# A change to a kernel

A Trainium2 kernel in Tile. Each change is traced through the code before it is run; then its result is given, and at the end why.

## The inputs

From the reference program:

~~~python
kernel_name = 'mk_cond_seq_d1_seqx_r2_a9e13e'
_drawn_inputs = setup_inputs
def setup_inputs(seed: int=0):
    np.random.seed(seed)
    _w = jnp.asarray
    def _rec_inputs():
        import jax
        import jax.numpy as jnp
        _rk = jax.random.key(seed)
        x = 7.22e-05 + 1 * jax.random.normal(jax.random.fold_in(_rk, 1), (2, 2048, 512), jnp.float32)
        _lenS = 2048 - jax.random.randint(jax.random.fold_in(_rk, 7), (2,), 0, max(1, 2048 // 4) + 1, jnp.int32)
        _lenS2 = 2048 - jax.random.randint(jax.random.fold_in(_rk, 8), (2,), 0, max(1, 2048 // 4) + 1, jnp.int32)
        cond_1024 = 0.0061147 + 1.02565 * jax.random.normal(jax.random.fold_in(_rk, 11), (2, 512), jnp.float32)
        return (x, cond_1024)
    x, cond_1024 = _rec_inputs()
    def _L0_cond_setup():
        import jax, jax.numpy as jnp
        import numpy as np
        DIM = 512
        FF_MULT = 2
        EPS = 1e-06
        def _ln(x):
            mu = jnp.mean(x, axis=-1, keepdims=True)
            var = jnp.mean(jnp.square(x - mu), axis=-1, keepdims=True)
            return (x - mu) * jax.lax.rsqrt(var + EPS)
        key = jax.random.key(seed)
        ks = jax.random.split(key, 12)
        b, n, d = (4, 1024, DIM)
        h = FF_MULT * d
        s = lambda fan_in: 1.0 / np.sqrt(fan_in)
        return {'x': jax.random.normal(ks[0], (b, n, d), jnp.float32), 't': jax.random.normal(ks[1], (b, d), jnp.float32), 'ada_w': jax.random.normal(ks[2], (d, 6 * d), jnp.float32) * s(d), 'ada_b': jnp.zeros((6 * d,), jnp.float32), 'ssm_w1': jax.random.normal(ks[3], (d, d), jnp.float32) * s(d), 'ssm_b1': jnp.zeros((d,), jnp.float32), 'ssm_w2': jax.random.normal(ks[4], (d, d), jnp.float32) * s(d), 'ssm_b2': jnp.zeros((d,), jnp.float32), 'ff_w1': jax.random.normal(ks[5], (d, h), jnp.float32) * s(d), 'ff_b1': jnp.zeros((h,), jnp.float32), 'ff_w2': jax.random.normal(ks[6], (h, d), jnp.float32) * s(h), 'ff_b2': jnp.zeros((d,), jnp.float32)}
    _L0_cond_all = _L0_cond_setup()
    _L0_cond_in = {k: v for k, v in _L0_cond_all.items() if k in ('ada_w', 'ada_b', 'ssm_w1', 'ssm_b1', 'ssm_w2', 'ssm_b2', 'ff_w1', 'ff_b1', 'ff_w2', 'ff_b2')}
    del _L0_cond_all
    return {'x': x, 'cond_1024': cond_1024, 'L0_cond_ada_w': _L0_cond_in['ada_w'], 'L0_cond_ada_b': _L0_cond_in['ada_b'], 'L0_cond_ssm_w1': _L0_cond_in['ssm_w1'], 'L0_cond_ssm_b1': _L0_cond_in['ssm_b1'], 'L0_cond_ssm_w2': _L0_cond_in['ssm_w2'], 'L0_cond_ssm_b2': _L0_cond_in['ssm_b2'], 'L0_cond_ff_w1': _L0_cond_in['ff_w1'], 'L0_cond_ff_b1': _L0_cond_in['ff_b1'], 'L0_cond_ff_w2': _L0_cond_in['ff_w2'], 'L0_cond_ff_b2': _L0_cond_in['ff_b2']}
def setup_inputs(seed=0):
    import zlib
    import numpy as np
    out = dict(_drawn_inputs(seed))
    spreads = {'L0_cond_ada_b': (0.0, 0.1),
     'L0_cond_ssm_b1': (0.0, 0.1),
     'L0_cond_ssm_b2': (0.0, 0.1),
     'L0_cond_ff_b1': (0.0, 0.1),
     'L0_cond_ff_b2': (0.0, 0.1)}
    factors = {}
    for name, (base, spread) in spreads.items():
        noise = np.random.default_rng([zlib.crc32(name.encode()), seed]).standard_normal(out[name].shape)
        drawn = base * np.exp(spread * noise) if base else spread * noise
        out[name] = jnp.asarray(drawn.astype(out[name].dtype))
    for name, factor in factors.items():
        out[name] = (out[name] * factor).astype(out[name].dtype)
    return out
~~~

## The kernel

This version passes the check below.

~~~python
from contextlib import ExitStack
import concourse.bass as bass
import concourse.tile as tile
from concourse import mybir
from concourse._compat import with_exitstack
from concourse.masks import make_identity
F32 = mybir.dt.float32
AF = mybir.ActivationFunctionType
ALU = mybir.AluOpType
EPS = 1e-06
@with_exitstack
def kernel_body(
    ctx: ExitStack,
    tc: tile.TileContext,
    x: bass.AP,
    cond: bass.AP,
    ada_w: bass.AP,
    ada_b: bass.AP,
    w1: bass.AP,
    b1: bass.AP,
    w2: bass.AP,
    b2: bass.AP,
    fw1: bass.AP,
    fb1: bass.AP,
    fw2: bass.AP,
    fb2: bass.AP,
    out: bass.AP,
):
    nc = tc.nc
    P = 128
    B, N, D = x.shape
    H = fw1.shape[1]
    KD = D // P
    KH = H // P
    C = 4
    TB = C * P
    NBLK = B * N // TB
    PER_B = N // TB
    NADA = ada_w.shape[1] // D
    const = ctx.enter_context(tc.tile_pool(name="const", bufs=1))
    adap = ctx.enter_context(tc.tile_pool(name="ada", bufs=4))
    xp = ctx.enter_context(tc.tile_pool(name="x", bufs=4))
    work = ctx.enter_context(tc.tile_pool(name="work", bufs=1))
    small = ctx.enter_context(tc.tile_pool(name="small", bufs=3))
    ps_t = ctx.enter_context(tc.tile_pool(name="ps_t", bufs=2, space=bass.MemoryType.PSUM))
    ps_h = ctx.enter_context(tc.tile_pool(name="ps_h", bufs=3, space=bass.MemoryType.PSUM))
    ps_o = ctx.enter_context(tc.tile_pool(name="ps_o", bufs=3, space=bass.MemoryType.PSUM))
    x_blk = x.flatten_outer_dims().rearrange("(i p c) d -> i p c d", p=P, c=C)
    out_blk = out.flatten_outer_dims().rearrange("(i p c) d -> i p c d", p=P, c=C)
    R_COND, R_ADA = 0, B * KD
    R_B1 = R_ADA + NADA * KD
    R_FB1 = R_B1 + KD
    ROWS = R_FB1 + KH
    rows = const.tile([ROWS, P], F32, tag="rows", name="rows")
    nc.sync.dma_start(out=rows[R_COND:R_ADA, :], in_=cond.rearrange("b (k p) -> (b k) p", p=P))
    nc.sync.dma_start(out=rows[R_ADA:R_B1, :], in_=ada_b.rearrange("(k p) -> k p", p=P))
    nc.sync.dma_start(out=rows[R_B1:R_FB1, :], in_=b1.rearrange("(k p) -> k p", p=P))
    nc.sync.dma_start(out=rows[R_FB1:ROWS, :], in_=fb1.rearrange("(k p) -> k p", p=P))
    xs = {}
    def load_x(i):
        xs[i] = xp.tile([P, C, D], F32, tag="x", name=f"x_{i}")
        nc.sync.dma_start(out=xs[i], in_=x_blk[i])
    ada = {}
    def load_ada(g):
        ada[g] = adap.tile([P, KD, D], F32, tag="ada", name=f"ada_{g}")
        nc.sync.dma_start(
            out=ada[g], in_=ada_w[:, g * D : (g + 1) * D].rearrange("(k p) n -> p k n", p=P)
        )
    def load_w(name, w):
        t = const.tile([P, w.shape[0] // P, w.shape[1]], F32, tag=name, name=name)
        nc.sync.dma_start(out=t, in_=w.rearrange("(k p) n -> p k n", p=P))
        return t
    def load_row(name, row):
        t = const.tile([P, D], F32, tag=name, name=name)
        nc.sync.dma_start(out=t, in_=row.unsqueeze(0).to_broadcast([P, D]))
        return t
    load_x(0)
    load_ada(0)
    load_ada(1)
    w1_sb = load_w("w1", w1)
    load_ada(2)
    gb_bc = {2: load_row("gb_msa", ada_b[2 * D : 3 * D])}
    w2_sb = load_w("w2", w2)
    b2_bc = load_row("b2_bc", b2)
    load_x(1)
    load_ada(3)
    fw1_sb = load_w("fw1", fw1)
    load_ada(4)
    load_ada(5)
    gb_bc[5] = load_row("gb_mlp", ada_b[5 * D : 6 * D])
    fw2_sb = load_w("fw2", fw2)
    fb2_bc = load_row("fb2_bc", fb2)
    load_x(2)
    ident = const.tile([P, P], F32, tag="ident", name="ident")
    make_identity(nc, ident)
    colsT = const.tile([P, ROWS], F32, tag="colsT", name="colsT")
    pt = ps_t.tile([P, 512], F32, tag="t", name="rowsT")
    nc.tensor.transpose(pt[:, :ROWS], rows, ident[:ROWS, :ROWS])
    nc.vector.tensor_copy(colsT, pt[:, :ROWS])
    b1T = colsT[:, R_B1:R_FB1]
    fb1T = colsT[:, R_FB1:ROWS]
    siluT = const.tile([P, KD, B], F32, tag="siluT", name="siluT")
    nc.scalar.activation(
        siluT.rearrange("p k b -> p b k"),
        colsT[:, R_COND:R_ADA].rearrange("p (b k) -> p b k", b=B),
        AF.Silu,
    )
    silu_bc = const.tile([P, KD * B, P], F32, tag="silu_bc", name="silu_bc")
    nc.vector.tensor_copy(
        silu_bc,
        siluT.rearrange("p k b -> p (k b)").unsqueeze(2).to_broadcast([P, KD * B, P]),
    )
    def modulation(g0):
        m = const.tile([P, 2 * KD, B], F32, tag=f"mod_{g0}", name=f"mod_{g0}")
        pm = ps_t.tile([P, 512], F32, tag="t", name=f"pmod_{g0}")
        pv = pm[:, : 2 * KD * B].rearrange("p (j b) -> p j b", b=B)
        for j in range(2 * KD):
            g, n = g0 + j // KD, j % KD
            for k in range(KD):
                nc.tensor.matmul(
                    pv[:, j, :],
                    ada[g][:, k, n * P : (n + 1) * P],
                    siluT[:, k, :],
                    start=(k == 0),
                    stop=(k == KD - 1),
                )
        bias = colsT[:, R_ADA + g0 * KD : R_ADA + (g0 + 2) * KD]
        nc.vector.tensor_tensor(
            m, pv, bias.unsqueeze(2).to_broadcast([P, 2 * KD, B]), ALU.add
        )
        nc.vector.tensor_scalar(m[:, KD:, :], m[:, KD:, :], 1.0, None, ALU.add)
        return m
    def gates(g):
        found = []
        for b in range(B):
            pg = ps_o.tile([P, D], F32, tag="o", name=f"pgate_{g}_{b}")
            for k in range(KD):
                nc.tensor.matmul(
                    pg, silu_bc[:, k * B + b, :], ada[g][:, k, :], start=(k == 0), stop=(k == KD - 1)
                )
            t = const.tile([P, D], F32, tag=f"gate_{g}_{b}", name=f"gate_{g}_{b}")
            nc.vector.tensor_tensor(t, pg, gb_bc[g], ALU.add)
            found.append(t)
        return found
    def norm(i, which):
        xt = xs[i]
        st = small.tile([P, C, nc.vector.BN_STATS_DIM], F32, tag="st", name=f"st{which}_{i}")
        mv = small.tile([P, C, nc.vector.BN_AGGR_DIM], F32, tag="mv", name=f"mv{which}_{i}")
        for c in range(C):
            nc.vector.bn_stats(st[:, c, :], xt[:, c, :])
            nc.vector.bn_aggr(mv[:, c, :], st[:, c, :])
        ve = small.tile([P, C], F32, tag="ve", name=f"ve{which}_{i}")
        nc.vector.tensor_scalar(ve, mv[:, :, 1], EPS, None, ALU.add)
        sd = small.tile([P, C], F32, tag="sd", name=f"sd{which}_{i}")
        nc.scalar.activation(sd, ve, AF.Sqrt)
        r = small.tile([P, C], F32, tag="r", name=f"r{which}_{i}")
        nc.vector.reciprocal(r, sd)
        e = small.tile([P, C], F32, tag="e", name=f"e{which}_{i}")
        nc.vector.tensor_tensor(e, r, r, ALU.mult)
        nc.vector.tensor_tensor(e, e, ve, ALU.mult)
        nc.vector.tensor_scalar(e, e, -0.5, 1.5, ALU.mult, ALU.add)
        rstd = small.tile([P, C], F32, tag="rstd", name=f"rstd{which}_{i}")
        nc.vector.tensor_tensor(rstd, r, e, ALU.mult)
        xn = work.tile([P, C, D], F32, tag="xn", name=f"xn{which}_{i}", bufs=2)
        for c in range(C):
            nc.vector.tensor_scalar(
                xn[:, c, :], xt[:, c, :], mv[:, c, 0:1], rstd[:, c : c + 1], ALU.subtract, ALU.mult
            )
        return xn
    def modulated(i, which, xn, mod):
        b = i // PER_B
        nT = work.tile([P, KD, TB], F32, tag=f"nT{which}", name=f"nT{which}_{i}")
        for k in range(KD):
            pt = ps_t.tile([P, TB], F32, tag="t", name=f"pt{which}_{i}_{k}")
            for c in range(C):
                nc.tensor.transpose(
                    pt[:, c * P : (c + 1) * P], xn[:, c, k * P : (k + 1) * P], ident
                )
            shift, scale = mod[:, k, b : b + 1], mod[:, KD + k, b : b + 1]
            if k % 2 == 0:
                nc.vector.tensor_scalar(nT[:, k, :], pt, scale, shift, ALU.mult, ALU.add)
            else:
                nc.scalar.activation(nT[:, k, :], pt, AF.Identity, bias=shift, scale=scale)
        return nT
    def hidden(i, which, nT, w, bT, func):
        K = w.shape[2] // P
        hT = work.tile([P, K, TB], F32, tag=f"hT{which}", name=f"hT{which}_{i}")
        for m in range(K):
            ph = ps_h.tile([P, TB], F32, tag="h", name=f"ph{which}_{i}_{m}")
            for k in range(KD):
                nc.tensor.matmul(
                    ph, w[:, k, m * P : (m + 1) * P], nT[:, k, :], start=(k == 0), stop=(k == KD - 1)
                )
            nc.scalar.activation(hT[:, m, :], ph, func, bias=bT[:, m : m + 1])
        return hT
    def residual(i, which, hT, w, b_bc, gate, slots, add):
        K = w.shape[1]
        for c in slots:
            po = ps_o.tile([P, D], F32, tag="o", name=f"po{which}_{i}_{c}")
            for k in range(K):
                nc.tensor.matmul(
                    po, hT[:, k, c * P : (c + 1) * P], w[:, k, :], start=(k == 0), stop=(k == K - 1)
                )
            t = work.tile([P, D], F32, tag="res", name=f"res{which}_{i}_{c}", bufs=3)
            nc.vector.tensor_tensor(t, po, b_bc, ALU.add)
            nc.gpsimd.tensor_tensor(t, t, gate[i // PER_B], ALU.mult)
            add.tensor_tensor(xs[i][:, c, :], xs[i][:, c, :], t, ALU.add)
    def store(i, half):
        s = slice(half * C // 2, (half + 1) * C // 2)
        nc.sync.dma_start(out=out_blk[i][:, s, :], in_=xs[i][:, s, :])
    mod_msa = modulation(0)
    n1 = modulated(0, 1, norm(0, 1), mod_msa)
    n2 = mod_mlp = gate_msa = gate_mlp = None
    for i in range(-1, NBLK):
        nxt, h1 = i + 1 < NBLK, None
        if i >= 0 and i + 3 < NBLK:
            load_x(i + 3)
        if nxt:
            h1 = hidden(i + 1, 1, n1, w1_sb, b1T, AF.Gelu)
        if gate_msa is None:
            gate_msa = gates(2)
        if i >= 0:
            h2 = hidden(i, 2, n2, fw1_sb, fb1T, AF.Gelu_apprx_tanh)
        if nxt:
            residual(i + 1, 1, h1, w2_sb, b2_bc, gate_msa, range(C), nc.vector)
            xn2 = norm(i + 1, 2)
        if i + 2 < NBLK:
            xn1 = norm(i + 2, 1)
        if mod_mlp is None:
            mod_mlp = modulation(3)
            gate_mlp = gates(5)
        if i >= 0:
            residual(i, 2, h2, fw2_sb, fb2_bc, gate_mlp, range(C // 2), nc.gpsimd)
            store(i, 0)
        if i + 2 < NBLK:
            n1 = modulated(i + 2, 1, xn1, mod_msa)
        if i >= 0:
            residual(i, 2, h2, fw2_sb, fb2_bc, gate_mlp, range(C // 2, C), nc.gpsimd)
            store(i, 1)
        if nxt:
            n2 = modulated(i + 1, 2, xn2, mod_mlp)
_INS = [
    "x",
    "cond_1024",
    "L0_cond_ada_w",
    "L0_cond_ada_b",
    "L0_cond_ssm_w1",
    "L0_cond_ssm_b1",
    "L0_cond_ssm_w2",
    "L0_cond_ssm_b2",
    "L0_cond_ff_w1",
    "L0_cond_ff_b1",
    "L0_cond_ff_w2",
    "L0_cond_ff_b2",
]
_OUTS = [((2, 2048, 512), "float32")]
def kernel(**inputs):
    import numpy as _np
    import concourse.bacc as _bacc
    import concourse.tile as _tile
    from concourse import mybir as _mybir
    from concourse.bass_utils import run_bass_kernel_spmd as _run
    nc = _bacc.Bacc("TRN2", target_bir_lowering=False, num_devices=1)
    arrays, args = {}, []
    for name in _INS:
        a = _np.ascontiguousarray(inputs[name])
        arrays[f"in_{name}_dram"] = a
        args.append(
            nc.dram_tensor(
                f"in_{name}_dram", a.shape, _mybir.dt.from_np(a.dtype), kind="ExternalInput"
            ).ap()
        )
    for i, (shape, dtype) in enumerate(_OUTS):
        dt = _mybir.dt.from_np(_np.dtype(dtype))
        args.append(nc.dram_tensor(f"out_{i}_dram", shape, dt, kind="ExternalOutput").ap())
    with _tile.TileContext(nc) as tc:
        kernel_body(tc, *args)
    r = _run(nc, [arrays], core_ids=[0])
    got = tuple(r.results[0][f"out_{i}_dram"] for i in range(len(_OUTS)))
    return got[0]
~~~

## The check

Each version is built for the chip and then run in the instruction-level simulator with its race detector on. The run must end, and the outputs must be finite and agree with the reference within bounds. A version can fail by a data race, a semaphore race, a deadlock, NaN or inf, wrong values, a read of memory that it has not written, or a refusal by the build. The simulator fills memory that was never written with NaN and refuses most reads of bytes that still belong to an earlier tile. Tile gives a tile its slot at its first write; tiles of one tag take their slots in the order in which the code first writes them, while other ready work may be reordered; a deadlock over slots is found when the kernel is built.

## Change 1, to the kernel above

~~~diff
--- before.py
+++ after.py
@@ -34,17 +34,18 @@
     KH = H // P
     C = 4
     TB = C * P
+    HT = TB // 2
     NBLK = B * N // TB
     PER_B = N // TB
     NADA = ada_w.shape[1] // D
     const = ctx.enter_context(tc.tile_pool(name="const", bufs=1))
-    adap = ctx.enter_context(tc.tile_pool(name="ada", bufs=4))
-    xp = ctx.enter_context(tc.tile_pool(name="x", bufs=4))
+    big = ctx.enter_context(tc.tile_pool(name="big", bufs=8))
+    sums = ctx.enter_context(tc.tile_pool(name="sums", bufs=5))
     work = ctx.enter_context(tc.tile_pool(name="work", bufs=1))
     small = ctx.enter_context(tc.tile_pool(name="small", bufs=3))
     ps_t = ctx.enter_context(tc.tile_pool(name="ps_t", bufs=2, space=bass.MemoryType.PSUM))
-    ps_h = ctx.enter_context(tc.tile_pool(name="ps_h", bufs=3, space=bass.MemoryType.PSUM))
-    ps_o = ctx.enter_context(tc.tile_pool(name="ps_o", bufs=3, space=bass.MemoryType.PSUM))
+    ps_g = ctx.enter_context(tc.tile_pool(name="ps_g", bufs=2, space=bass.MemoryType.PSUM))
+    ctx.enter_context(tc.manual_schedule(engines={mybir.EngineType.PE}))
     x_blk = x.flatten_outer_dims().rearrange("(i p c) d -> i p c d", p=P, c=C)
     out_blk = out.flatten_outer_dims().rearrange("(i p c) d -> i p c d", p=P, c=C)
     R_COND, R_ADA = 0, B * KD
@@ -56,22 +57,24 @@
     nc.sync.dma_start(out=rows[R_ADA:R_B1, :], in_=ada_b.rearrange("(k p) -> k p", p=P))
     nc.sync.dma_start(out=rows[R_B1:R_FB1, :], in_=b1.rearrange("(k p) -> k p", p=P))
     nc.sync.dma_start(out=rows[R_FB1:ROWS, :], in_=fb1.rearrange("(k p) -> k p", p=P))
+    def big_tile(name):
+        return big.tile([P, KD, D], F32, tag="big", name=name)
     xs = {}
     def load_x(i):
-        xs[i] = xp.tile([P, C, D], F32, tag="x", name=f"x_{i}")
+        xs[i] = big_tile(f"x_{i}")
         nc.sync.dma_start(out=xs[i], in_=x_blk[i])
     ada = {}
     def load_ada(g):
-        ada[g] = adap.tile([P, KD, D], F32, tag="ada", name=f"ada_{g}")
+        ada[g] = big_tile(f"ada_{g}")
         nc.sync.dma_start(
             out=ada[g], in_=ada_w[:, g * D : (g + 1) * D].rearrange("(k p) n -> p k n", p=P)
         )
-    def load_w(name, w):
-        t = const.tile([P, w.shape[0] // P, w.shape[1]], F32, tag=name, name=name)
+    def load_w(name, w, t=None):
+        if t is None:
+            t = const.tile([P, w.shape[0] // P, w.shape[1]], F32, tag=name, name=name)
         nc.sync.dma_start(out=t, in_=w.rearrange("(k p) n -> p k n", p=P))
         return t
-    def load_row(name, row):
-        t = const.tile([P, D], F32, tag=name, name=name)
+    def load_row(t, row):
         nc.sync.dma_start(out=t, in_=row.unsqueeze(0).to_broadcast([P, D]))
         return t
     load_x(0)
@@ -79,18 +82,17 @@
     load_ada(1)
     w1_sb = load_w("w1", w1)
     load_ada(2)
-    gb_bc = {2: load_row("gb_msa", ada_b[2 * D : 3 * D])}
+    brows = big_tile("brows")
+    gb_bc = {2: load_row(brows[:, 0, :], ada_b[2 * D : 3 * D])}
     w2_sb = load_w("w2", w2)
-    b2_bc = load_row("b2_bc", b2)
+    b2_bc = load_row(brows[:, 1, :], b2)
     load_x(1)
     load_ada(3)
     fw1_sb = load_w("fw1", fw1)
     load_ada(4)
-    load_ada(5)
-    gb_bc[5] = load_row("gb_mlp", ada_b[5 * D : 6 * D])
+    gb_bc[5] = load_row(brows[:, 2, :], ada_b[5 * D : 6 * D])
     fw2_sb = load_w("fw2", fw2)
-    fb2_bc = load_row("fb2_bc", fb2)
-    load_x(2)
+    fb2_bc = load_row(brows[:, 3, :], fb2)
     ident = const.tile([P, P], F32, tag="ident", name="ident")
     make_identity(nc, ident)
     colsT = const.tile([P, ROWS], F32, tag="colsT", name="colsT")
@@ -105,7 +107,7 @@
         colsT[:, R_COND:R_ADA].rearrange("p (b k) -> p b k", b=B),
         AF.Silu,
     )
-    silu_bc = const.tile([P, KD * B, P], F32, tag="silu_bc", name="silu_bc")
+    silu_bc = sums.tile([P, KD * B, P], F32, tag="s", name="silu_bc")
     nc.vector.tensor_copy(
         silu_bc,
         siluT.rearrange("p k b -> p (k b)").unsqueeze(2).to_broadcast([P, KD * B, P]),
@@ -133,15 +135,81 @@
     def gates(g):
         found = []
         for b in range(B):
-            pg = ps_o.tile([P, D], F32, tag="o", name=f"pgate_{g}_{b}")
+            pg = ps_g.tile([P, D], F32, tag="x", name=f"pgate_{g}_{b}")
             for k in range(KD):
                 nc.tensor.matmul(
                     pg, silu_bc[:, k * B + b, :], ada[g][:, k, :], start=(k == 0), stop=(k == KD - 1)
                 )
-            t = const.tile([P, D], F32, tag=f"gate_{g}_{b}", name=f"gate_{g}_{b}")
+            t = work.tile([P, D], F32, tag="gate", name=f"gate_{g}_{b}", bufs=3)
             nc.vector.tensor_tensor(t, pg, gb_bc[g], ALU.add)
             found.append(t)
         return found
+    def quarters(lo, hi, a, b):
+        return {"11": lo[:, :, a], "12": hi[:, :, a], "21": lo[:, :, b], "22": hi[:, :, b]}
+    def sums_of_first(q, s, eng, eng2=None):
+        eng2 = eng2 or eng
+        eng.tensor_tensor(s[1], q["11"], q["21"], ALU.subtract)
+        eng.tensor_tensor(q["21"], q["21"], q["22"], ALU.add)
+        eng2.tensor_tensor(s[0], q["21"], q["11"], ALU.subtract)
+        eng2.tensor_tensor(s[2], q["12"], s[0], ALU.subtract)
+    def sums_of_second(q, s, eng, eng2=None):
+        eng2 = eng2 or eng
+        eng.tensor_tensor(s[1], q["22"], q["12"], ALU.subtract)
+        eng.tensor_tensor(q["12"], q["12"], q["11"], ALU.subtract)
+        eng2.tensor_tensor(s[0], q["22"], q["12"], ALU.subtract)
+        eng2.tensor_tensor(s[2], q["21"], s[0], ALU.subtract)
+    def first_operands(q, s):
+        return {"P1": q["11"], "P2": q["12"], "P3": s[2], "P4": q["22"], "P5": q["21"], "P6": s[0], "P7": s[1]}
+    def second_operands(q, s):
+        return {"P1": q["11"], "P2": q["21"], "P3": q["22"], "P4": s[2], "P5": q["12"], "P6": s[0], "P7": s[1]}
+    def weight_of_first(name, w_sb):
+        K, M = w_sb.shape[1], w_sb.shape[2]
+        s = const.tile([P, 3, K // 2, M // 2], F32, tag=f"{name}_s", name=f"{name}_s")
+        lo, hi = w_sb[:, : K // 2, :], w_sb[:, K // 2 :, :]
+        q = quarters(lo, hi, slice(0, M // 2), slice(M // 2, M))
+        s = [s[:, j] for j in range(3)]
+        sums_of_first(q, s, nc.vector)
+        return first_operands(q, s)
+    w2_s, fw2_s = [
+        const.tile([P, 3, w.shape[0] // P // 2, D // 2], F32, tag=f"{n}_s", name=f"{n}_s")
+        for n, w in (("w2", w2), ("fw2", fw2))
+    ]
+    def weight_of_second(w_sb, s, gate, eng):
+        K = w_sb.shape[1]
+        for k in range(K):
+            eng.tensor_tensor(w_sb[:, k, :], w_sb[:, k, :], gate, ALU.mult)
+        lo, hi = w_sb[:, : K // 2, :], w_sb[:, K // 2 :, :]
+        q = {
+            "11": lo[:, :, : D // 2],
+            "12": lo[:, :, D // 2 :],
+            "21": hi[:, :, : D // 2],
+            "22": hi[:, :, D // 2 :],
+        }
+        s = [s[:, j] for j in range(3)]
+        sums_of_second(q, s, eng)
+        return second_operands(q, s)
+    ORDER = ("P1", "P2", "P6", "P5", "P7", "P3", "P4")
+    BANK = {"P1": "y", "P6": "y", "P7": "y", "P4": "y", "P2": "x", "P5": "v", "P3": "v"}
+    def group(name, kdim, lhs, rhs, after):
+        ps = {}
+        for p in ORDER:
+            b = BANK[p]
+            fresh = b not in ps
+            if fresh:
+                ps[b] = ps_g.tile([P, 2, HT], F32, tag=b, name=f"p{b}_{name}")
+            for j in range(2):
+                for k in range(kdim):
+                    nc.tensor.matmul(
+                        ps[b][:, j, :],
+                        lhs(p, j, k),
+                        rhs(p, j, k),
+                        start=(fresh and j == 0 and k == 0),
+                        stop=(p in ("P2", "P3", "P4") and k == kdim - 1),
+                        skip_group_check=True,
+                    )
+            after(p, ps)
+    def tmp(name):
+        return work.tile([P, 2, HT], F32, tag="tmp", name=name, bufs=4)
     def norm(i, which):
         xt = xs[i]
         st = small.tile([P, C, nc.vector.BN_STATS_DIM], F32, tag="st", name=f"st{which}_{i}")
@@ -161,81 +229,183 @@
         nc.vector.tensor_scalar(e, e, -0.5, 1.5, ALU.mult, ALU.add)
         rstd = small.tile([P, C], F32, tag="rstd", name=f"rstd{which}_{i}")
         nc.vector.tensor_tensor(rstd, r, e, ALU.mult)
-        xn = work.tile([P, C, D], F32, tag="xn", name=f"xn{which}_{i}", bufs=2)
+        xn = []
         for c in range(C):
+            t = work.tile([P, D], F32, tag="xn", name=f"xn{which}_{i}_{c}", bufs=4)
             nc.vector.tensor_scalar(
-                xn[:, c, :], xt[:, c, :], mv[:, c, 0:1], rstd[:, c : c + 1], ALU.subtract, ALU.mult
+                t, xt[:, c, :], mv[:, c, 0:1], rstd[:, c : c + 1], ALU.subtract, ALU.mult
             )
+            xn.append(t)
         return xn
     def modulated(i, which, xn, mod):
         b = i // PER_B
-        nT = work.tile([P, KD, TB], F32, tag=f"nT{which}", name=f"nT{which}_{i}")
+        nT = big_tile(f"nT{which}_{i}")
         for k in range(KD):
             pt = ps_t.tile([P, TB], F32, tag="t", name=f"pt{which}_{i}_{k}")
             for c in range(C):
                 nc.tensor.transpose(
-                    pt[:, c * P : (c + 1) * P], xn[:, c, k * P : (k + 1) * P], ident
+                    pt[:, c * P : (c + 1) * P], xn[c][:, k * P : (k + 1) * P], ident
                 )
             shift, scale = mod[:, k, b : b + 1], mod[:, KD + k, b : b + 1]
             if k % 2 == 0:
                 nc.vector.tensor_scalar(nT[:, k, :], pt, scale, shift, ALU.mult, ALU.add)
             else:
                 nc.scalar.activation(nT[:, k, :], pt, AF.Identity, bias=shift, scale=scale)
-        return nT
-    def hidden(i, which, nT, w, bT, func):
-        K = w.shape[2] // P
-        hT = work.tile([P, K, TB], F32, tag=f"hT{which}", name=f"hT{which}_{i}")
-        for m in range(K):
-            ph = ps_h.tile([P, TB], F32, tag="h", name=f"ph{which}_{i}_{m}")
-            for k in range(KD):
-                nc.tensor.matmul(
-                    ph, w[:, k, m * P : (m + 1) * P], nT[:, k, :], start=(k == 0), stop=(k == KD - 1)
-                )
-            nc.scalar.activation(hT[:, m, :], ph, func, bias=bT[:, m : m + 1])
-        return hT
-    def residual(i, which, hT, w, b_bc, gate, slots, add):
-        K = w.shape[1]
-        for c in slots:
-            po = ps_o.tile([P, D], F32, tag="o", name=f"po{which}_{i}_{c}")
-            for k in range(K):
-                nc.tensor.matmul(
-                    po, hT[:, k, c * P : (c + 1) * P], w[:, k, :], start=(k == 0), stop=(k == K - 1)
-                )
-            t = work.tile([P, D], F32, tag="res", name=f"res{which}_{i}_{c}", bufs=3)
-            nc.vector.tensor_tensor(t, po, b_bc, ALU.add)
-            nc.gpsimd.tensor_tensor(t, t, gate[i // PER_B], ALU.mult)
-            add.tensor_tensor(xs[i][:, c, :], xs[i][:, c, :], t, ALU.add)
+        s = sums.tile([P, 3, KD // 2, HT], F32, tag="s", name=f"nS{which}_{i}")
+        s = [s[:, j] for j in range(3)]
+        lo, hi = nT[:, : KD // 2, :], nT[:, KD // 2 :, :]
+        q = {"11": lo[:, :, :HT], "12": lo[:, :, HT:], "21": hi[:, :, :HT], "22": hi[:, :, HT:]}
+        sums_of_second(q, s, nc.gpsimd)
+        return second_operands(q, s)
+    def hidden(i, which, rhs, wops, bT, func, lo, hi, g):
+        m0 = 2 * g
+        half = bT.shape[1] // 2
+        tmps = {}
+        name = f"h{which}_{i}_{g}"
+        def bias(r):
+            cols = bT[:, r * half + m0 : r * half + m0 + 2]
+            return cols.unsqueeze(2).to_broadcast([P, 2, HT])
+        def act(dst, r, src, col):
+            nc.scalar.activation(dst[:, m0 : m0 + 2, col * HT : (col + 1) * HT], src, func)
+        def after(p, ps):
+            if p == "P1":
+                tmps["s1"] = tmp(f"s1{name}")
+                nc.vector.tensor_tensor(tmps["s1"], ps["y"], bias(0), ALU.add)
+            elif p == "P2":
+                nc.vector.tensor_tensor(tmps["s1"], ps["x"], tmps["s1"], ALU.add)
+                act(lo, 0, tmps["s1"], 0)
+            elif p == "P6":
+                tmps["u2"] = tmp(f"u2{name}")
+                nc.vector.tensor_tensor(tmps["u2"], ps["y"], bias(0), ALU.add)
+            elif p == "P5":
+                tmps["s5"] = tmp(f"s5{name}")
+                nc.vector.tensor_tensor(tmps["s5"], ps["v"], bias(1), ALU.add)
+            elif p == "P7":
+                nc.vector.tensor_tensor(tmps["s5"], ps["y"], tmps["s5"], ALU.add)
+                act(hi, 1, tmps["s5"], 1)
+            elif p == "P3":
+                nc.vector.tensor_tensor(tmps["u2"], ps["v"], tmps["u2"], ALU.add)
+                act(lo, 0, tmps["u2"], 1)
+            else:
+                for j in range(2):
+                    nc.scalar.activation(
+                        hi[:, m0 + j, :HT], ps["y"][:, j, :], func, bias=bT[:, half + m0 + j : half + m0 + j + 1]
+                    )
+        group(
+            name,
+            KD // 2,
+            lambda p, j, k: wops[p][:, k, (m0 + j) * P : (m0 + j + 1) * P],
+            lambda p, j, k: rhs[p][:, k, :],
+            after,
+        )
+    def add_bias(i, gb):
+        for c in range(C):
+            nc.gpsimd.tensor_tensor(xs[i][:, c, :], xs[i][:, c, :], gb, ALU.add)
+    def residual(i, which, hops, wops, kdim):
+        xt = xs[i]
+        F = D // 2
+        q = {
+            "11": xt[:, 0:2, :F],
+            "12": xt[:, 0:2, F:],
+            "21": xt[:, 2:4, :F],
+            "22": xt[:, 2:4, F:],
+        }
+        name = f"o{which}_{i}"
+        add = lambda o, a, b: nc.vector.tensor_tensor(o, a, b, ALU.add)
+        def after(p, ps):
+            if p == "P1":
+                add(q["11"], ps["y"], q["11"])
+            elif p == "P2":
+                add(q["11"], ps["x"], q["11"])
+            elif p == "P6":
+                add(q["12"], ps["y"], q["12"])
+            elif p == "P5":
+                add(q["22"], ps["v"], q["22"])
+            elif p == "P7":
+                add(q["22"], ps["y"], q["22"])
+            elif p == "P3":
+                add(q["12"], ps["v"], q["12"])
+            else:
+                add(q["21"], ps["y"], q["21"])
+        group(
+            name,
+            kdim,
+            lambda p, j, k: hops(p, j, k),
+            lambda p, j, k: wops[p][:, k, :],
+            after,
+        )
     def store(i, half):
         s = slice(half * C // 2, (half + 1) * C // 2)
         nc.sync.dma_start(out=out_blk[i][:, s, :], in_=xs[i][:, s, :])
+    def first_ops(i):
+        hA = big_tile(f"hA_{i}")
+        lo, hi = hA[:, : KD // 2, :], hA[:, KD // 2 :, :]
+        hidden(i, 1, n1, w1_ops, b1T, AF.Gelu, lo, hi, 0)
+        s = sums.tile([P, 3, KD // 2, HT], F32, tag="s", name=f"hSA_{i}")
+        s = [s[:, j] for j in range(3)]
+        q = quarters(lo, hi, slice(0, HT), slice(HT, TB))
+        sums_of_first(q, s, nc.gpsimd)
+        ops = first_operands(q, s)
+        return lambda p, j, k: ops[p][:, k, j * P : (j + 1) * P]
+    def second_ops(i):
+        lo, hi = big_tile(f"hClo_{i}"), big_tile(f"hChi_{i}")
+        parts = []
+        for g in range(KH // 4):
+            hidden(i, 2, n2, fw1_ops, fb1T, AF.Gelu_apprx_tanh, lo, hi, g)
+            s = sums.tile([P, 3, 2, HT], F32, tag="s", name=f"hSC_{i}_{g}")
+            s = [s[:, j] for j in range(3)]
+            q = quarters(lo[:, 2 * g : 2 * g + 2, :], hi[:, 2 * g : 2 * g + 2, :], slice(0, HT), slice(HT, TB))
+            sums_of_first(q, s, nc.gpsimd)
+            parts.append(first_operands(q, s))
+        return lambda p, j, k: parts[k // 2][p][:, k % 2, j * P : (j + 1) * P]
+    def gate_bias(gate, row, name):
+        t = work.tile([P, D], F32, tag="gb", name=name, bufs=2)
+        if row.space == bass.MemoryType.DRAM:
+            row = load_row(t, row)
+        nc.gpsimd.tensor_tensor(t, gate, row, ALU.mult)
+        return t
+    w1_ops = weight_of_first("w1", w1_sb)
     mod_msa = modulation(0)
     n1 = modulated(0, 1, norm(0, 1), mod_msa)
     n2 = mod_mlp = gate_msa = gate_mlp = None
+    w2_ops = fw2_ops = fw1_ops = gb2 = gfb2 = None
     for i in range(-1, NBLK):
-        nxt, h1 = i + 1 < NBLK, None
-        if i >= 0 and i + 3 < NBLK:
-            load_x(i + 3)
+        nxt, h1, h2 = i + 1 < NBLK, None, None
         if nxt:
-            h1 = hidden(i + 1, 1, n1, w1_sb, b1T, AF.Gelu)
+            h1 = first_ops(i + 1)
+        if i >= 0:
+            h2 = second_ops(i)
         if gate_msa is None:
             gate_msa = gates(2)
-        if i >= 0:
-            h2 = hidden(i, 2, n2, fw1_sb, fb1T, AF.Gelu_apprx_tanh)
+            load_ada(5)
         if nxt:
-            residual(i + 1, 1, h1, w2_sb, b2_bc, gate_msa, range(C), nc.vector)
+            b = (i + 1) // PER_B
+            if (i + 1) % PER_B == 0:
+                if b:
+                    load_w("w2", w2, w2_sb)
+                w2_ops = weight_of_second(w2_sb, w2_s, gate_msa[b], nc.gpsimd)
+                gb2 = gate_bias(gate_msa[b], b2 if b else b2_bc, f"gb2_{b}")
+            add_bias(i + 1, gb2)
+            residual(i + 1, 1, h1, w2_ops, KD // 2)
             xn2 = norm(i + 1, 2)
         if i + 2 < NBLK:
-            xn1 = norm(i + 2, 1)
+            if i >= 0:
+                load_x(i + 2)
+            n1 = modulated(i + 2, 1, norm(i + 2, 1), mod_msa)
         if mod_mlp is None:
+            fw1_ops = weight_of_first("fw1", fw1_sb)
             mod_mlp = modulation(3)
             gate_mlp = gates(5)
         if i >= 0:
-            residual(i, 2, h2, fw2_sb, fb2_bc, gate_mlp, range(C // 2), nc.gpsimd)
+            b = i // PER_B
+            if i % PER_B == 0:
+                if b:
+                    load_w("fw2", fw2, fw2_sb)
+                fw2_ops = weight_of_second(fw2_sb, fw2_s, gate_mlp[b], nc.gpsimd)
+                gfb2 = gate_bias(gate_mlp[b], fb2 if b else fb2_bc, f"gfb2_{b}")
+            add_bias(i, gfb2)
+            residual(i, 2, h2, fw2_ops, KH // 2)
             store(i, 0)
-        if i + 2 < NBLK:
-            n1 = modulated(i + 2, 1, xn1, mod_msa)
-        if i >= 0:
-            residual(i, 2, h2, fw2_sb, fb2_bc, gate_mlp, range(C // 2, C), nc.gpsimd)
             store(i, 1)
         if nxt:
             n2 = modulated(i + 1, 2, xn2, mod_mlp)
~~~

### Trace

**Step 1, the hunks in order.**
- Pools: `ada` and `x` (4 slots each) become `big` (8 slots, 8 KiB each); `sums` has 5 slots; `ps_h` and `ps_o` become `ps_g`, 2 bufs with tags x, y, v; PE is put under `tc.manual_schedule`.
- Loads: x, ada, and the broadcast rows (`brows`) share tag `big`; `load_ada(5)` and `load_x(2)` move later; `load_w` may write into an existing tile.
- `silu_bc` moves to tag `s`; gate tiles go to `work` tag `gate`, bufs=3.
- Weight sums, operand tables and `group` are new: seven products over banks x, y, v.
- `norm`: `xn` goes from one `[P, C, D]` tile with bufs=2 to four `[P, D]` tiles with tag `xn`, bufs=4.
- `modulated`: writes a `big` tile, reads `xn[c]`, and makes an `s` tile of sums.
- `hidden`, `residual`, `first_ops`, `second_ops`, `gate_bias`: rewritten round the products.
- Main loop: `n1 = modulated(i + 2, 1, norm(i + 2, 1), mod_msa)` now follows `xn2 = norm(i + 1, 2)`; `n2 = modulated(i + 1, 2, xn2, mod_mlp)` stays last.

**Step 2, space.** PSUM: `ps_t` 2 banks plus `ps_g` 3 tags × 2 = 8, exactly full.
SBUF per partition in bytes: const has rows 512, w1 and w2 16384, fw1 and fw2 32768, ident 512, colsT 192, siluT 32, two mods 128, and sums tiles 6144+12288+6144+12288 = 36864, together 87392.
`big` is 65536, `sums` 5 × 6144 = 30720. `work` has gate 6144, tmp 8192, xn 8192 and gb 4096, together 26624. `small` is 3 × 288 = 864.
The total is 211136. The Trainium skill's SBUF page leaves about 208 KiB after the descriptor scratch, so about 1,700 bytes remain. It fits, narrowly.

**Step 3, do the products form the right sums?** Bank y takes P1, P6, P7, P4 in that order; x takes P2; v takes P5, then P3. Quarter 11 gets P1+P2, 12 gets (P1+P6)+(P5+P3), 22 gets P5+(P1+P6+P7), and 21 gets P1+P6+P7+P4.
With `s[2]` of the second operand being `q21 - s0`, P4 carries the negated Winograd sum, which matches. The algebra is consistent.

**Step 4, the accumulate flags.** `start=(fresh and j == 0 and k == 0)` fires once per bank tile. The Trainium skill's PSUM page says such a start clears the written bits over the whole 2 KiB bank, so j=1's first matmul finds its bits clear and overwrites its own 256 columns. Later products add. The mid-group reads of y by Vector are allowed by the hardware when synchronised, and Tile orders Vector's read and PE's next write to the same tile. No fault here.

**Step 5, operand shapes and engines.** `ps["y"]` is `[128, 2, 256]`, and `xt[:, 0:2, :F]` is `[128, 2, 256]`. Weight slice `wops[p][:, k, (m0+j)*P : ...]` lies within 256 columns for w1 and 512 for fw1 (m0 = 0 and 2). GpSimd instructions touch only SBUF, among it weights, `nT`, `lo`/`hi`, `xs`, gates. Each Vector add has at most one PSUM input. `row.space` on an AP is an attribute whose definition is not printed, so it stays open.

**Step 6, the `big` slots through the first trips.** First writes: x_0, ada_0, ada_1, ada_2, brows, x_1, ada_3, ada_4 fill eight. Ninth is nT1_0, which can take ada_0's slot: `modulation(0)` reads ada_0 and ada_1 earlier in PE order. Tenth, hA_0, takes ada_1's. Eleventh, ada_5, can take ada_2's slot after `gates(2)`, or nT1_0's after the hidden products. Twelfth is nT1_1: hA_0 is released by `residual(0, 1, ...)`, which precedes it. The prefix does not stall here.

**Step 7, the `xn` slots.** Could two normalised blocks be alive at once? The prologue calls `modulated(0, 1, norm(0, 1), mod_msa)`: four `xn1_0_c` tiles take all four slots, and their only readers, the transposes, follow immediately. They free the slots.

Trip i = -1: `xn2 = norm(i + 1, 2)` writes `xn2_0_0` to `xn2_0_3`. All four slots of tag `xn` are now held. Their only readers are in `n2 = modulated(i + 1, 2, xn2, mod_mlp)`, the last statement of the trip.

Before that statement, `if i + 2 < NBLK:` holds (1 < 8), and `modulated(i + 2, 1, norm(i + 2, 1), mod_msa)` runs. Its `norm(1, 1)` first-writes `xn1_1_0`, a fifth live tile in a tag with `bufs=4`. It must wait for the release of `xn2_0_0`.

**Step 8, can reordering rescue it?** The release of `xn2_0_0` needs the transposes of `modulated(0, 2, ...)`. Those are PE instructions, and `tc.manual_schedule(engines={mybir.EngineType.PE})` by its name keeps PE in code order; its body is not printed. In code order, the transposes of `modulated(1, 1, ...)`, which read `xn1_1_c`, come first. So `xn1_1_0` waits for transposes of `xn2_0`, and these stand behind transposes that wait for `xn1_1_0`.

Even if PE were free to reorder, the slot order closes the same ring. The transposes of `modulated(0, 2, ...)` write `pt2_0_0`, tag `t`, which comes after `pt1_1_0` to `pt1_1_3` in that tag. Tiles of one tag are first written in code order, and `pt1_1_0` cannot be written without `xn1_1_0`. Likewise `nT2_0` follows `nT1_1` in tag `big`. The cycle therefore does not hang on the unseen scheduler.

In the earlier version the same overlap existed, but `xn` had `bufs=2` of whole four-row tiles, eight rows altogether, so `xn2` and `xn1` were both resident. The new count halves that while the lifetimes still overlap.

**Step 9, the remaining places.** `gate` with bufs=3 holds two gates of group 2 and the first of group 5; the fourth, `gate_5_1`, needs `gate_2_0`, whose last readers are `weight_of_second` and `gate_bias` of batch 0, earlier in code, so it is free. `tmp` with 4 slots serves s1, u2, s5 in turn, with readers inside the same group. `sums` begins with silu_bc, nS1_0, hSA_0, then nS1_1 and so on; `silu_bc` is released after `gates(5)` in trip -1. `w2_sb` is reloaded for batch 1 through the same tile, with tracked readers. None of these precedes the ring of step 7.

**Step 10, weighing.** The slot cycle on `xn` is present on the very first trip and on every schedule that honours tag order. Numbers, flags and space look sound, and a refusal over some unseen builder name is only possible. The forecast is a deadlock over slots, reported when the kernel is built, with `xn1_1_0` waiting for `xn2_0_0`.

Verdict before the run: it deadlocks (chance of passing: 4 in 100).

### Result

The version deadlocked.

~~~text
DeadlockException: Deadlock detected!
Tile xn1_1_0_397 (needed by I-398, InstTensorScalarPtr from kernel.py::235) is waiting for a slot of tag 'xn' of pool 'work' (bufs=4); all of that tag's slots are held by xn2_0_0_367, xn2_0_1_369, xn2_0_2_371, xn2_0_3_373.
If the tiles on a line above must be live at the same time, raise bufs= for their tag or give some of them another tag.
  line 446, in kernel: with _tile.TileContext(nc) as tc:
~~~

## Trying a fix

Step 7 found this fault. The message's waiter, `xn1_1_0`, is its fifth tile, and the four holders are `xn2_0_0` to `xn2_0_3` in `bufs=4`. Step 2's roughly 1,700 spare bytes rule out four more 2048-byte slots, so `norm(i + 1, 2)` moves to its reader.

~~~diff
--- before.py
+++ after.py
@@ -388,5 +388,4 @@
             add_bias(i + 1, gb2)
             residual(i + 1, 1, h1, w2_ops, KD // 2)
-            xn2 = norm(i + 1, 2)
         if i + 2 < NBLK:
             if i >= 0:
@@ -409,5 +408,5 @@
             store(i, 1)
         if nxt:
-            n2 = modulated(i + 1, 2, xn2, mod_mlp)
+            n2 = modulated(i + 1, 2, norm(i + 1, 2), mod_mlp)
 _INS = [
     "x",
~~~

Each set of four `xn` tiles is now read before the next is written, and nothing between the old and new places changes `xs[i + 1]`. Space is unchanged. Recounted peaks are 8 live tiles in `big`, 4 in `sums`, 3 in `gate` and 2 in `gb`, all within their slots. What remains is a second fault that the build never reached, in the flags or values of the seven products; their algebra holds. Chance of passing: 87 in 100.

The patched version passed the check.

The run confirms that the moved call ends the slot cycle and that the check finds no second fault behind it; the patched version was not run on a chip. One recounted peak was too high: in code order `sums` holds at most 3 live tiles, not 4, for the last reader of `nS2_i` stands before the first write of `hSC_i_1`. Its five slots suffice either way. The patch cures the fault for the check, with `bufs=4` unchanged. It gives up an overlap: all of `norm(i + 1, 2)`, statistics included, now stands in code after `modulated(i + 2, 1, ...)` and `residual(i, 2, ...)`. After the patch no `norm` call in the printed code is reached while the `xn` tiles of an earlier call still have a reader to come.

## Why change 1 failed

The deciding rule is the check's own statement on slots: a tile gets its slot at its first write, and tiles of one tag are first written in code order. A tile whose only readers depend on a write that needs its slot, here through the order in tags `t` and `big`, is therefore never released. Before the change, `xn` had `bufs=2` of whole `[P, C, D]` tiles, which held the results of both `norm` calls.

On a chip. The build stops while the instructions are being ordered, so no program exists and nothing reaches a chip.

The trace in hindsight. Step 7 decided it. Step 8 made the ring independent of how PE is scheduled by adding the order in tags `t` and `big`; its reading of `tc.manual_schedule` rested on a name whose body is not printed.

The deciding steps 7 and 8 hold. The recount also bears out the 211136 bytes and the roughly 1,700 to spare in step 2, the eight PSUM banks, the eight first writes in `big` before `nT1_0`, and `gate_2_0` as the tile that `gate_5_1` replaces.

Step 5 left `row.space` open. The patched version keeps that line, so the pass settles it for the check, along with the space total, the product sums, the accumulate flags and the slots of the other tags. The trace named no second fault.

To carry over. When a change splits a multi-row tile into per-row tiles, count rows rather than `bufs`, and compare that with the rows of every result of the producer that is still unread when the producer is next called, plus the rows that this next call writes. If the count falls short, check whether the reader that frees a slot stands after the new first write in code order.
